# A change to a kernel

A Trainium2 kernel in raw Bass. Each change is traced through the code before it is run; then its result is given, and at the end why.

## The kernel

This version passes the check below. Parts that the changes do not touch are left out, as marked.

~~~python
from contextlib import ExitStack
import concourse.bass as bass
from concourse import mybir
from concourse.bass import ds
ALU = mybir.AluOpType
ACT = mybir.ActivationFunctionType
F32 = mybir.dt.float32
BF16 = mybir.dt.bfloat16
F32R = mybir.dt.float32r
U32 = mybir.dt.uint32
AX_X = mybir.AxisListType.X
P = 128
B, S, D = 2, 1024, 256
# ... lines 14 to 40 left out
class LayerNorm:
    def __init__(self, g, ctx, name, src, dst, dstT, banks, gain=None, bias=None):
        nc = g.nc
        self.g, self.src, self.dst, self.dstT, self.banks = g, src, dst, dstT, banks
        self.gain, self.bias = gain, bias
# ... lines 46 to 48 left out
        sb = lambda n, s: ctx.enter_context(nc.sbuf_tensor(f"{name}_{n}", s, F32))
# ... lines 50 to 66 left out
    def act(self, act):
        act.wait_ge(self.var_ready, 1)
        act.activation(self.std[:, :], self.mv[:, :, 1], ACT.Sqrt, bias=self.g.eps[:, 0:1]).then_inc(self.std_ready, 1)
        if self.dstT is None:
            return
        for t in range(NT):
# ... lines 73 to 77 left out
            else:
                for k in range(KD):
                    ins = act.activation(self.dstT[:, k, t * P:(t + 1) * P], bank[:, k * P:(k + 1) * P], ACT.Identity,
                                         bias=self.bias[:, k:k + 1], scale=self.gain[:, k:k + 1])
                ins.then_inc(self.xt_ready, 1)
    def pe(self, pe):
        for t in range(NT):
# ... lines 85 to 88 left out
            for k in range(KD):
                ins = pe.transpose(bank[:, k * P:(k + 1) * P], self.dst[:, t, k * P:(k + 1) * P], self.g.ident[:, :])
# ... lines 91 to 103 left out
def setup(g, ctx, a):
    nc = g.nc
    sb = lambda n, s, dt=F32: ctx.enter_context(nc.sbuf_tensor(n, s, dt))
    g.X = sb("X", [P, NT, D])
    g.XT = sb("XT", [P, KD, T])
    g.ident = sb("ident", [P, P])
# ... lines 110 to 113 left out
    g.PS = [g.ps[:, i, :] for i in range(8)]
    sem = g.semaphores("s_")
    x_loaded, const_chain = sem("x_loaded"), sem("const_chain")
    with nc.Block() as block:
# ... lines 118 to 122 left out
        def _(pool):
            ch = Chain(pool, const_chain)
            ch.add(pool.memset(g.ident[:, :], 0.0))
# ... lines 126 to 129 left out
            ch.add(pool.affine_select(out=g.ident[:, :], in_=g.ident[:, :], compare_op=ALU.not_equal, fill=1.0,
# ... lines 131 to 137 left out
def mamba(g, a):
    nc = g.nc
    PS = g.PS
    with ExitStack() as ctx:
        sb = lambda n, s, dt=F32: ctx.enter_context(nc.sbuf_tensor(n, s, dt))
# ... lines 143 to 192 left out
        with nc.Block() as block:
# ... lines 194 to 220 left out
            def _(pe):
# ... lines 222 to 224 left out
                for b in range(B):
# ... lines 226 to 267 left out
                    for blk in range(NBLK):
                        if blk == 0:
                            broadcast(0, 0)
                        for it in range(ITS):
# ... lines 272 to 282 left out
                            for h in range(HB):
                                ins = pe.matmul(PS[2 * c + h][:, :], g.ident[:, :], HC[:, step % RING, h * 512:(h + 1) * 512],
# ... lines 285 to 296 left out
            def _(act):
# ... lines 298 to 303 left out
                for b in range(B):
# ... lines 305 to 328 left out
                    for k in range(CI * HB):
                        act.wait_ge(dtp_ready, b * 8 + k + 1)
                        act.activation(EA(k), PS[k % 4][:, :], ACT.Abs, bias=dt_b[:, k % CI:k % CI + 1]).then_inc(abs_used, 1)
# ... lines 332 to 334 left out
                    for k in range(CI * HB):
                        act.wait_ge(exp_ready, b * 8 + k + 1)
                        act.activation(LN(k), EA(k), ACT.Ln, bias=1.0).then_inc(log_ready, 1)
# ... lines 338 to 360 left out
            def _(dve):
# ... lines 362 to 365 left out
                for b in range(B):
# ... lines 367 to 380 left out
                    for h in range(HB):
                        dve.wait_ge(xp_used, b * 2 + h + 1)
                        s = slice(h * 512, (h + 1) * 512)
# ... lines 384 to 395 left out
                    for k in range(CI * HB):
                        c, s = k % CI, slice(k // CI * 512, (k // CI + 1) * 512)
# ... lines 398 to 401 left out
                    for k in range(CI * HB):
                        c, s = k % CI, slice(k // CI * 512, (k // CI + 1) * 512)
# ... lines 404 to 410 left out
                    for blk in range(NBLK):
# ... lines 412 to 426 left out
                        for c in range(CPB):
                            for h in range(HB):
                                cc_, s = CPB * blk + c, slice(h * 512, (h + 1) * 512)
# ... lines 430 to 437 left out
NH, HD, SK = 16, 16, 77
# ... lines 439 to 444 left out
def attention(g, a, pre, sparse):
    nc = g.nc
    ps, PS = g.ps, g.PS
    with ExitStack() as ctx:
        sb = lambda n, s, dt=F32: ctx.enter_context(nc.sbuf_tensor(pre + n, s, dt))
# ... lines 450 to 505 left out
        with nc.Block() as block:
            @block.sync
            def _(sp):
                for dst, name in names:
                    src = a[name]
                    if dst.shape[0] == P and src.shape[0] == 1:
                        src = src.to_broadcast([P, src.shape[1]])
# ... lines 513 to 530 left out
            def _(pool):
# ... lines 532 to 550 left out
                if not sparse:
                    with pool.Fori(0, NT // 2) as j:
                        for u in range(2):
                            pool.wait_ge(rs_ready, 2 * j + u + 1)
                            pool.tensor_tensor(PN[:, u, :, :], PN[:, u, :, :],
                                               rs[:, u, :].unsqueeze(2).to_broadcast([P, NH, SK]),
                                               ALU.mult).then_inc(pn_ready, 1)
            @block.tensor
            def _(pe):
# ... lines 560 to 605 left out
                def transpose_weights(i):
                    pe.wait_ge(pn_ready, i + 1)
                    weights = PN[:, i % 2, :, :].rearrange("p h s -> p (h s)")
                    for h in range(2):
                        if i >= 1:
                            pe.wait_ge(pta_ready, 3 * (i - 1) + h + 1)
                        for m in range(NCH - 1):
                            ins = pe.transpose(PS[4 + h][:, m * P:(m + 1) * P], weights[:, h * HW + m * P:h * HW + (m + 1) * P],
                                               g.ident[:, :])
# ... lines 615 to 617 left out
                    for h in range(2):
                        ins = pe.transpose(PS[6][0:LASTW, h * P:(h + 1) * P], weights[:, (h + 1) * HW - LASTW:(h + 1) * HW],
                                           g.ident[:, :])
# ... lines 621 to 637 left out
                if sparse:
# ... lines 639 to 643 left out
                    pe.transpose(PS[4][0:2, 0:P], top[:, :], g.ident[:, :]).then_inc(topt_ready, 1)
# ... lines 645 to 659 left out
            def _(act):
                act.wait_ge(loaded, ALL)
                ch = Chain(act, act_chain)
                if not sparse:
                    ch.add(act.activation(LB[:, :, :], LB[:, :, :], ACT.Ln, bias=g.eps[:, 1:2]))
# ... lines 665 to 669 left out
                for k in range(KD):
                    act.wait_ge(k_ready, k + 1)
                    act.activation(KT[:, k, :], PS[4 + k][:, 0:B * SK], ACT.Identity, bias=bk[:, k:k + 1]).then_inc(kt_ready, 1)
# ... lines 673 to 675 left out
                for j in range(T // 512):
                    for f in range(KD):
                        act.wait_ge(q_ready, k + 1)
                        act.activation(QT[:, f, j * 512:(j + 1) * 512], PS[4 + k % 2][:, :], ACT.Identity,
                                       bias=bq[:, f:f + 1], scale=HD ** -0.5).then_inc(q_used, 1)
# ... lines 681 to 717 left out
            def _(dve):
# ... lines 719 to 725 left out
                for h in range(2):
                    for b in range(B):
                        dve.wait_ge(kt_ready, h + 1)
                        dve.tensor_tensor(KBD[:, h, b, :, :], KT[:, h, b * SK:(b + 1) * SK].unsqueeze(1).to_broadcast([P, HALF, SK]),
                                          hmask[:, :].unsqueeze(2).to_broadcast([P, HALF, SK]), ALU.mult).then_inc(kbd_ready, 1)
                if sparse:
# ... lines 732 to 739 left out
                    first = Z8[:, :, 0:1].to_broadcast([P, NT * NH, 8])
                    ch(dve.tensor_tensor(W8[:, :, :], Z8[:, :, :], first, ALU.subtract))
                    ch.add(dve.tensor_tensor_scan(flat(CS), flat(reset), flat(W8), 0.0, ALU.mult, ALU.add))
                    ch.add(dve.tensor_tensor(T8[:, :, :], W8[:, :, :], rank[:, :].unsqueeze(1).to_broadcast([P, NT * NH, 8]), ALU.mult))
# ... lines 744 to 761 left out
                    with dve.If(widest >= 8):
                        with dve.Fori(0, NEWTON) as it:
                            with dve.Fori(0, NT) as i:
                                thv = th[:, ds(i * NH, NH)]
                                dve.tensor_tensor(nt_d, SC[:, ds(i, 1), :, :].rearrange("p a h s -> p (a h) s"),
                                                  thv.unsqueeze(2).to_broadcast([P, NH, SK]), ALU.subtract)
# ... lines 768 to 784 left out
                if sparse:
                    def weights(i, u):
                        thv = th[:, ds(i * NH, NH)]
                        dve.tensor_tensor(PN[:, u, :, :], SC[:, ds(i, 1), :, :].rearrange("p a h s -> p (a h) s"),
                                          thv.unsqueeze(2).to_broadcast([P, NH, SK]), ALU.subtract).then_inc(pn_ready, 1)
# ... lines 790 to 802 left out
                else:
                    dve.wait_ge(lb_ready, 1)
                    def round_(n, u, scores=True, output=True):
                        dve.wait_ge(sc_ready, n + 1)
                        if scores:
                            for q in range(4):
                                ins = dve.tensor_tensor(SC[:, u, 4 * q:4 * q + 4, :], PS[q][:, 0:HW // 2].rearrange("p (h s) -> p h s", s=SK),
                                                        LB[:, ds(n, 1), :].to_broadcast([P, 4, SK]), ALU.add)
# ... lines 811 to 813 left out
                        if scores:
                            dve.wait_ge(sc_used, n + 1)
                            ch(dve.tensor_reduce(mx[:, u, :], SC[:, u, :, :], AX_X, ALU.max))
                            dve.tensor_tensor(SC[:, u, :, :], SC[:, u, :, :], mx[:, u, :].unsqueeze(2).to_broadcast([P, NH, SK]),
# ... lines 818 to 849 left out
class Router:
# ... lines 851 to 853 left out
        sb = lambda n, s, dt=F32: ctx.enter_context(nc.sbuf_tensor(pre + "r_" + n, s, dt))
        sem = g.semaphores(pre + "r_")
        self.sb = sb
# ... lines 857 to 860 left out
        self.PL = sb("PL", [P, NT, E])
# ... lines 862 to 882 left out
    def wide(self, x):
        return x.unsqueeze(2).to_broadcast([P, NT, E])
    def row(self, x):
        return x.unsqueeze(1).to_broadcast([P, NT, E])
# ... lines 887 to 901 left out
def ffn0(g, a):
    nc, PS = g.nc, g.PS
    with ExitStack() as ctx:
        sb = lambda n, s, dt=F32: ctx.enter_context(nc.sbuf_tensor("f0_" + n, s, dt))
# ... lines 906 to 910 left out
        gate, low, loc, slot, keep, gk, t1 = (sb(n, [P, NT]) for n in ("gate", "low", "loc", "slot", "keep", "gk", "t1"))
# ... lines 912 to 929 left out
        with nc.Block() as block:
# ... lines 931 to 979 left out
            def _(pe):
# ... lines 981 to 985 left out
                for e in range(E):
                    pe.wait_ge(di_loaded[e % 2], 16 * (e // 2 + 1))
                    for s in range(CB):
                        if CB * e + s >= 2:
                            pe.wait_ge(dit_ready, CB * e + s - 1)
                        for k in range(KD):
                            ins = pe.transpose(PS[s][:, k * P:(k + 1) * P], DI[:, e % 2, s, k * P:(k + 1) * P], g.ident[:, :])
# ... lines 993 to 1027 left out
            def _(dve):
# ... lines 1029 to 1045 left out
                ch(dve.scalar_tensor_tensor(slot[:, :], low[:, :], float(CAP), loc[:, :], ALU.mult, ALU.add))
                ch(dve.tensor_scalar(t1[:, :], keep[:, :], -BIG, BIG + float(E * CAP), ALU.mult, ALU.add))
                ch(dve.tensor_tensor(put[:, :], slot[:, :], t1[:, :], ALU.add))
                ch(dve.tensor_scalar(get[:, :], slot[:, :], float(E * CAP), float(E * CAP - 1), ALU.add, ALU.min))
# ... lines 1050 to 1061 left out
def ffn1(g, a):
    nc, PS = g.nc, g.PS
    I32 = mybir.dt.int32
    with ExitStack() as ctx:
        sb = lambda n, s, dt=F32: ctx.enter_context(nc.sbuf_tensor("f1_" + n, s, dt))
        sem = g.semaphores("f1_")
        WSZ = 2 * KD * F + FC * D
        PART = WSZ // 3
        W = sb("W", [P, 4 * WSZ], F32R)
# ... lines 1071 to 1093 left out
        zeroed, cleared, consts = sem("zeroed"), sem("cleared"), sem("consts")
# ... lines 1095 to 1104 left out
        with nc.Block() as block:
# ... lines 1106 to 1126 left out
            def _(pool):
                pool.memset(zeros[:, :], 0.0).then_inc(zeroed, 1)
                rt.pool(pool)
                pool.iota(blk[:, :], pattern=[[1, MB]], base=0, channel_multiplier=0,
                          allow_small_or_imprecise_dtypes=True).then_inc(consts, 1)
# ... lines 1132 to 1134 left out
                def split(e):
                    for q in range(3):
                        p = 3 * e + q
                        hi = W[:, (e % 2) * 2 * WSZ + q * PART:(e % 2) * 2 * WSZ + (q + 1) * PART]
                        lo = W[:, (e % 2) * 2 * WSZ + WSZ + q * PART:(e % 2) * 2 * WSZ + WSZ + (q + 1) * PART]
                        pool.wait_ge(w_loaded[q], 16 * (e + 1))
                        pool.tensor_tensor(hi, stage[:, q, :], zeros[:, 0:1].to_broadcast([P, PART]), ALU.add).then_inc(hi_ready, 1)
                        pool.wait_ge(hi_ready, p + 1)
                        pool.tensor_tensor(lo, stage[:, q, :], hi.bitcast(F32), ALU.subtract).then_inc(lo_ready, 1)
# ... lines 1144 to 1172 left out
            def _(pe):
# ... lines 1174 to 1177 left out
                def take_rows(k):
# ... lines 1179 to 1181 left out
                    for kd in range(KD):
                        ins = pe.transpose(PS[6][:, kd * P:(kd + 1) * P], DI[:, k % 3, kd * P:(kd + 1) * P], g.ident[:, :])
                    ins.then_inc(dtp_ready, 1)
                def products(out, hi, lo, at, n, first, last):
                    pe.matmul(out, hi, W[:, ds(at, n)], start=first, stop=False)
                    pe.matmul(out, hi, W[:, ds(at + WSZ, n)], start=False, stop=False)
                    return pe.matmul(out, lo, W[:, ds(at, n)], start=False, stop=last)
# ... lines 1189 to 1202 left out
                def turn(k):
# ... lines 1204 to 1206 left out
                    for hf in range(2):
                        for c in range(4):
                            f = 4 * hf + c
                            ins = pe.transpose(PS[7 if hf else 4][:, c * P:(c + 1) * P], HH[:, k % 2, f * P:(f + 1) * P], g.ident[:, :])
# ... lines 1211 to 1234 left out
            def _(act):
# ... lines 1236 to 1239 left out
                def rows(k):
                    act.wait_ge(dtp_ready, k + 1)
                    act.activation(DIT[:, 0, k % 2, :, :], PS[6][:, 0:D].rearrange("p (k n) -> p k n", k=KD), ACT.Copy).then_inc(dit_ready, 1)
                rows(0)
                for k in range(MB + 1):
# ... lines 1245 to 1249 left out
                    if k + 1 < MB:
                        rows(k + 1)
# ... lines 1252 to 1260 left out
            def _(dve):
# ... lines 1262 to 1311 left out
                dve.wait_ge(consts, 1)
                ch(dve.tensor_tensor(cmp[:, :, :], blk[:, :].unsqueeze(2).to_broadcast([P, MB, E]),
                                     ends[:, :].unsqueeze(1).to_broadcast([P, MB, E]), ALU.is_ge))
# ... lines 1315 to 1351 left out
NC = S // CL
PAIRS, HDW = 4, 64
# ... lines 1354 to 1365 left out
def resolvent(g, a, Hrow, XN, gamma):
    nc, PS = g.nc, g.PS
    with ExitStack() as ctx:
        sb = lambda n, s, dt=F32: ctx.enter_context(nc.sbuf_tensor("r_" + n, s, dt))
# ... lines 1370 to 1385 left out
        W = sb("W", [34, NC + 1, 4])
# ... lines 1387 to 1404 left out
        with nc.Block() as block:
            @block.sync
            def _(s):
# ... lines 1408 to 1415 left out
                for half in range(2):
                    for b in range(B):
                        lo = 64 * half + NC * b
                        s.dma_start(Q[32 * half + b:32 * half + b + 1, :, :, :, :].rearrange("a c x y z -> a c (x y z)"),
                                    MM[lo:lo + NC, :, :, :].rearrange("p x y z -> p (x y z)")).then_inc(q_loaded, 16)
                s.wait_ge(ia_ready, 1)
                for half in range(2):
                    for b in range(B):
                        lo = 64 * half + NC * b
                        s.dma_start(A0[lo:lo + NC, :], IA[32 * half + b:32 * half + b + 1, :, :]).then_inc(a0_loaded, 16)
# ... lines 1426 to 1435 left out
            def _(pe):
# ... lines 1437 to 1446 left out
                for t in range(NT):
                    ins = pe.transpose(PS[0][:, 2 * t:2 * t + 2], POT[:, t * P:(t + 1) * P], g.ident[0:2, 0:2])
# ... lines 1449 to 1455 left out
            def _(act):
# ... lines 1457 to 1460 left out
                for j in range(4):
                    act.wait_ge(pot_ready, j + 1)
                    act.activation(POT[:, j * 512:(j + 1) * 512], PS[4 + j][0:2, :], ACT.Identity, bias=b_pot[:, 0:1]).then_inc(pot_copied, 1)
                for q, t in enumerate((sp, sg)):
# ... lines 1465 to 1467 left out
                    act.activation(t[:, 3, :], t[:, 2, :], ACT.Ln, bias=1.0).then_inc(abs_out, 1)
            @block.vector
            def _(dve):
# ... lines 1471 to 1503 left out
                    ch(dve.scalar_tensor_tensor(tm[:, :, :], cur, DD[:, 0, k:k + 1], old, ALU.mult, ALU.subtract))
                    ch.add(dve.scalar_tensor_tensor(new[:, 0, :], cur[:, 1, :], nDi[:, k:k + 1], tm[:, 0, :], ALU.mult, ALU.add))
                    ch.add(dve.scalar_tensor_tensor(new[:, 1, :], cur[:, 0, :], DD[:, 1, k:k + 1], tm[:, 1, :], ALU.mult, ALU.add))
                    ch.sync()
                    if k % 8 == 7:
                        rescale(M[:, :, :, :].rearrange("p k c s -> p (k c s)"))
                dve.tensor_copy(MM[:, 0, :, :], M[:, CL % 3, :, :])
                dve.tensor_copy(MM[:, 1, :, :], M[:, (CL + 2) % 3, :, :]).then_inc(mm_ready, 1)
                dve.wait_ge(potT_ready, 1)
                ch(dve.tensor_copy(sg[:, 0, :], PS[0][:, 1:2 * NT:2]))
                softplus(sg, 1, gamma[:, :])
                dve.wait_ge(q_loaded, 64)
                dve.wait_ge(ones_ready, 2)
                for lo, hi, rev in ((0, 32, False), (32, 34, True)):
                    src = Q[lo:hi, ::-1] if rev else Q[lo:hi, :]
                    for rr, cc, comp, sign in ((0, 0, 0, 1.0), (0, 1, 1, -1.0), (1, 0, 1, 1.0), (1, 1, 0, 1.0)):
                        for x in range(2):
                            ch.add(dve.tensor_scalar(RM[lo:hi, :, x, rr, :, cc], src[:, :, x, comp, :], sign, None, ALU.mult))
                ch.add(dve.memset(W[:, :, :], 0.0))
                ch.sync()
                ch(dve.memset(W[:, 0, 0:1], 1.0))
                for j in range(NC):
                    ch(dve.tensor_tensor(wt[:, :, :], RM[:, j, :, :, :, :].rearrange("p x r s c -> p (x r) (s c)"),
                                         W[:, j, :].unsqueeze(1).to_broadcast([34, 4, 4]), ALU.mult))
                    ch(dve.tensor_reduce(W[:, j + 1, :], wt[:, :, :], AX_X, ALU.add))
                    if j % 4 == 3:
                        w = W[:, j + 1, :]
                        ch(dve.tensor_reduce(wm[:, :], w, AX_X, ALU.max, apply_absolute_value=True))
                        ch(dve.tensor_scalar(wm[:, :], wm[:, :], 1e-30, None, ALU.max))
                        ch(dve.reciprocal(wr[:, :], wm[:, :]))
                        ch(dve.tensor_scalar(w, w, wr[:, 0:1], None, ALU.mult))
                u, v = W[:, 0:NC, 0:2], W[:, 0:NC, 2:4]
                ch.add(dve.tensor_tensor(uu[:, :, :], u, u, ALU.mult))
                ch.sync()
                ch(dve.tensor_tensor(un[:, :], uu[:, :, 0], uu[:, :, 1], ALU.add))
                ch(dve.tensor_scalar(un[:, :], un[:, :], 1e-37, None, ALU.max))
                ch(dve.reciprocal(un[:, :], un[:, :]))
                for comp, p0, p1, op in ((0, (0, 0), (1, 1), ALU.add), (1, (1, 0), (0, 1), ALU.subtract)):
                    ch.add(dve.tensor_tensor(ia[:, :], v[:, :, p0[0]], u[:, :, p0[1]], ALU.mult))
                    ch.add(dve.tensor_tensor(ib[:, :], v[:, :, p1[0]], u[:, :, p1[1]], ALU.mult))
                    ch.sync()
                    ch(dve.tensor_tensor(ia[:, :], ia[:, :], ib[:, :], op))
                    ch.add(dve.tensor_tensor(IA[0:32, :, comp], ia[0:32, :], un[0:32, :], ALU.mult))
                    ch.add(dve.tensor_tensor(IA[32:34, ::-1, comp], ia[32:34, :], un[32:34, :], ALU.mult))
                    ch.sync()
                dve.sem_inc(ia_ready, 1)
                dve.wait_ge(a0_loaded, 64)
                ch(dve.tensor_tensor(AA[:, :, 0], DD[:, :, 0], A0[:, :], ALU.subtract))
                for k in range(1, CL):
                    ch(dve.tensor_tensor(sq[:, :], AA[:, :, k - 1], AA[:, :, k - 1], ALU.mult))
                    ch(dve.tensor_reduce(nrm[:, :], sq[:, :], AX_X, ALU.add))
                    ch(dve.reciprocal(rn[:, :], nrm[:, :]))
                    ch.add(dve.scalar_tensor_tensor(AA[:, 1, k:k + 1], AA[:, 1, k - 1:k], rn[:, 0:1], DD[:, 1, k:k + 1], ALU.mult, ALU.add))
                    ch(dve.tensor_tensor(sq[:, 0:1], AA[:, 0, k - 1:k], rn[:, 0:1], ALU.mult))
                    ch(dve.tensor_tensor(AA[:, 0, k:k + 1], DD[:, 0, k:k + 1], sq[:, 0:1], ALU.subtract))
                dve.sem_inc(aa_ready, 1)
                dve.wait_ge(b2_loaded, 16)
                ch(dve.tensor_tensor(s2[:, :, :], AA[0:64, :, :], B2[:, :, ::-1], ALU.add))
                ch(dve.tensor_tensor(s2[:, :, :], s2[:, :, :], Dn[0:64, :, :], ALU.subtract))
                ch(dve.tensor_tensor(GG[:, :, :], s2[:, :, :], s2[:, :, :], ALU.mult))
                ch(dve.tensor_tensor(sn[:, :], GG[:, 0, :], GG[:, 1, :], ALU.add))
                ch(dve.reciprocal(sn[:, :], sn[:, :]))
                ch.add(dve.tensor_tensor(GG[:, 0, :], s2[:, 0, :], sn[:, :], ALU.mult))
                ch.add(dve.scalar_tensor_tensor(GG[:, 1, :], s2[:, 1, :], -1.0, sn[:, :], ALU.mult, ALU.mult))
                ch.sync()
                dve.sem_inc(gg_ready, 1)
                for t in range(NT):
                    dve.wait_ge(f_ready, t + 1)
                    dve.tensor_tensor(Hrow[:, t, :], Hrow[:, t, :], PS[1 + t % 2][:, 0:D], ALU.add).then_inc(f_used, 1)
def hebbian(g, a, Hrow, XN, gamma):
    nc, PS, ps = g.nc, g.PS, g.ps
    NP = PAIRS
    with ExitStack() as ctx:
        sb = lambda n, s, dt=F32: ctx.enter_context(nc.sbuf_tensor("h_" + n, s, dt))
        sem = g.semaphores("h_")
        g2, b2 = sb("g2", [P, KD]), sb("b2", [P, KD])
        w_qkv, w_out = sb("w_qkv", [P, KD, 3 * NP * P]), sb("w_out", [P, NP, D])
        b_qk, b_v, b_out = sb("b_qk", [P, 2 * NP]), sb("b_v", [P, NP * P]), sb("b_out", [P, D])
        blockd = sb("blockd", [P, P])
        Lc, Lt = sb("Lc", [P, NT]), sb("Lt", [P, NT])
# ... lines 1584 to 1590 stand in the diff
        QS = sb("QS", [P, 2, NP, P])
        PTm = sb("PTm", [P, 2, 2 * NP, P])
        HB = sb("HB", [P, 2, NP, P])
        WS = sb("WS", [P, NP, P])
        KVm = sb("KVm", [P, NP, P])
        ln = LayerNorm(g, ctx, "h_ln", Hrow, XN, g.XT, PS[0:4], g2, b2)
        loaded, chain, act_chain, consts = sem("loaded"), sem("chain"), sem("act_chain"), sem("consts")
        lc_ready, lc_copied, lb_ready, lb_used, dm_in, dm_out, eb_ready = (
            sem(n) for n in ("lc_ready", "lc_copied", "lb_ready", "lb_used", "dm_in", "dm_out", "eb_ready"))
        bo_added, ws_clear = sem("bo_added"), sem("ws_clear")
        qk_ready, qk_used, v_ready, vv_ready, vp_ready = (sem(n) for n in ("qk_ready", "qk_used", "v_ready", "vv_ready", "vp_ready"))
        kt_ready, ks_ready, s_ready, pt_ready, qs_ready = (sem(n) for n in ("kt_ready", "ks_ready", "s_ready", "pt_ready", "qs_ready"))
        o_ready, hb_ready, kv_ready, ws_ready, y_ready, y_used = (
            sem(n) for n in ("o_ready", "hb_ready", "kv_ready", "ws_ready", "y_ready", "y_used"))
        names = [(g2[:, :], "h_g2"), (b2[:, :], "h_b2"), (w_qkv[:, :, :], "h_w_qkv"), (w_out[:, :, :], "h_w_out"),
                 (b_qk[:, :], "h_b_qk"), (b_v[:, :], "h_b_v"), (b_out[:, :], "h_b_out")]
        ALL = 16 * len(names)
        GT = 4
        with nc.Block() as block:
            @block.sync
            def _(s):
                for dst, name in names:
                    src = a[name]
                    if src.shape[0] == 1:
                        src = src.to_broadcast([P, src.shape[1]])
                    s.dma_start(dst, src).then_inc(loaded, 16)
            @block.gpsimd
# ... lines 1618 to 1628 stand in the diff
                    pool.tensor_tensor(Hrow[:, t, :], Hrow[:, t, :], b_out[:, :], ALU.add).then_inc(bo_added, 1)
                for t in range(NT):
                    r = t % 2
                    pool.wait_ge(vv_ready, t + 1)
                    if t >= 2:
                        pool.wait_ge(o_ready, t - 1)
                    v = VV[:, r, :].rearrange("p (q h e) -> p q h e", h=2, e=HDW)
# ... lines 1636 to 1645 stand in the diff
                ln.pe(pe)
                pe.matmul(PS[4][:, 0:NT], g.upper[:, :], gamma[:, :], start=True, stop=True).then_inc(lc_ready, 1)
                pe.matmul(PS[5][:, 0:NT], g.ones[:, :], gamma[:, :], start=True, stop=True).then_inc(lc_ready, 1)
                for j in range(4):
                    if j >= 2:
                        pe.wait_ge(lb_used, j - 1)
                    for c in range(4):
                        t = 4 * j + c
                        ins = pe.matmul(PS[6 + j % 2][:, c * P:(c + 1) * P], gamma[:, t:t + 1].to_broadcast([P, P]), g.upper[:, :],
# ... lines 1655 to 1666 stand in the diff
                        ins.then_inc(qk_ready, 1)
                def tile_in(t):
                    r, tt = (t // GT) % 2, t % GT
                    if t >= 1:
                        pe.wait_ge(vv_ready, t)
                    for kd in range(KD):
# ... lines 1673 to 1711 stand in the diff
                    for q in range(NP):
                        ins = pe.matmul(PS[7][:, q * P:(q + 1) * P], KS[:, r, q * P:(q + 1) * P], VV[:, r, q * P:(q + 1) * P],
                                        start=True, stop=True)
                    ins.then_inc(kv_ready, 1)
                    pe.wait_ge(hb_ready, t + 1)
                    pe.wait_ge(ks_ready, min(t + 2, NT))
                    if t == NT - 1:
                        pe.wait_ge(y_used, t)
                    for q in range(NP):
                        ins = pe.matmul(PS[3][:, 0:D], HB[:, r, q, :], w_out[:, q, :], start=(q == 0), stop=(q == NP - 1))
                    ins.then_inc(y_ready, 1)
                for t in range(NT + 1):
                    if t < NT and t % GT == 0:
                        group(t // GT)
                    if t < NT:
                        tile_in(t)
                    if t >= 1:
                        tile_out(t - 1)
            @block.scalar
            def _(act):
                ch = Chain(act, act_chain)
                act.wait_ge(loaded, ALL)
                ln.act(act)
                for q, (dst, bank) in enumerate(((Lc, 4), (Lt, 5))):
                    act.wait_ge(lc_ready, q + 1)
                    act.activation(dst[:, :], PS[bank][:, 0:NT], ACT.Copy).then_inc(lc_copied, 1)
                for j in range(4):
                    act.wait_ge(lb_ready, j + 1)
                    act.activation(EB[:, 4 * j:4 * j + 4, :], PS[6 + j % 2][:, :].rearrange("p (t n) -> p t n", n=P), ACT.Exp,
                                   scale=-DT_STEP).then_inc(eb_ready, 1)
                act.wait_ge(dm_in, 1)
                act.activation(DM[:, :, :], DM[:, :, :], ACT.Exp, scale=-DT_STEP)
                act.activation(ks[:, :], ks[:, :], ACT.Exp, scale=-DT_STEP)
                act.activation(dec[:, :], Lt[:, :], ACT.Exp, scale=-DT_STEP).then_inc(dm_out, 1)
                for t in range(NT + 1):
                    if t < NT and t % GT == 0:
# ... lines 1748 to 1754 stand in the diff
                            act.wait_ge(dm_out, 2)
                        if t >= 2:
                            act.wait_ge(kv_ready, t - 1)
                        act.activation(KS[:, t % 2, :], PS[3][:, :], ACT.Copy, scale=ks[:, t:t + 1]).then_inc(ks_ready, 1)
                    if t >= 1:
                        act.wait_ge(o_ready, t)
                        if t >= 3:
                            act.wait_ge(y_ready, t - 2)
                        act.activation(HB[:, (t - 1) % 2, :, :], PS[6][:, :].rearrange("p (q n) -> p q n", n=P), ACT.Copy).then_inc(hb_ready, 1)
            @block.vector
            def _(dve):
                ch = Chain(dve, chain)
                ln.dve(dve)
                dve.wait_ge(lc_copied, 2)
                for j in range(4):
                    dve.wait_ge(eb_ready, j + 1)
                    for c in range(4):
                        t = 4 * j + c
                        ins = dve.tensor_scalar(DM[:, t, :], PS[6 + j % 2][:, c * P:(c + 1) * P], Lc[:, t:t + 1], 0.0,
                                                ALU.subtract, ALU.max)
                    ins.then_inc(lb_used, 1)
                dve.tensor_tensor(ks[:, :], Lt[:, :], Lc[:, :], ALU.subtract).then_inc(dm_in, 1)
                dve.wait_ge(dm_out, 1)
                ch.add(dve.tensor_scalar(ks[:, :], ks[:, :], ETA, None, ALU.mult))
                ch.add(dve.tensor_scalar(DM[:, :, :], DM[:, :, :], ETA, None, ALU.mult))
                ch.sync()
# ... lines 1781 to 1787 stand in the diff
                    r = t % 2
                    dve.wait_ge(v_ready, t + 1)
                    if t >= 2:
                        dve.wait_ge(kv_ready, t - 1)
                        dve.wait_ge(vp_ready, 2 * (t - 1))
                    dve.tensor_tensor(VV[:, r, :], PS[2][:, :], b_v[:, :], ALU.add).then_inc(vv_ready, 1)
                    dve.wait_ge(s_ready, t + 1)
                    if t >= 2:
                        dve.wait_ge(o_ready, t - 1)
                    dve.tensor_tensor(PTm[:, r, :, :], ps[:, 4:6, :].rearrange("p b (h n) -> p (b h) n", n=P),
                                      DM[:, t:t + 1, :].to_broadcast([P, 2 * NP, P]), ALU.mult).then_inc(pt_ready, 1)
                def tile_out(t):
                    dve.wait_ge(kv_ready, t + 1)
                    dve.wait_ge(o_ready, t + 1)
                    if t % TB == TB - 1:
                        dve.memset(WS[:, :, :], 0.0).then_inc(ws_ready, 1)
                    else:
                        ch(dve.tensor_tensor(KVm[:, :, :], PS[7][:, :].rearrange("p (q n) -> p q n", n=P),
                                             blockd[:, :].unsqueeze(1).to_broadcast([P, NP, P]), ALU.mult))
                        dve.scalar_tensor_tensor(WS[:, :, :], WS[:, :, :], dec[:, t:t + 1], KVm[:, :, :], ALU.mult, ALU.add).then_inc(ws_ready, 1)
                    dve.wait_ge(ws_ready, t + 1)
                    dve.wait_ge(y_ready, t + 1)
                    dve.tensor_tensor(Hrow[:, t, :], Hrow[:, t, :], PS[3][:, 0:D], ALU.add).then_inc(y_used, 1)
                dve.wait_ge(bo_added, NT)
                for t in range(NT + 1):
                    if t < NT:
                        tile_in(t)
                    if t >= 1:
                        tile_out(t - 1)
def gelu_ffn(g, a, Hrow, XN):
    nc, PS = g.nc, g.PS
    with ExitStack() as ctx:
        sb = lambda n, s, dt=F32: ctx.enter_context(nc.sbuf_tensor("g_" + n, s, dt))
        sem = g.semaphores("g_")
        g3, b3 = sb("g3", [P, KD]), sb("b3", [P, KD])
        w1, w2 = sb("w1", [P, KD, F]), sb("w2", [P, FC, D])
        bf1, bf2 = sb("bf1", [P, FC]), sb("bf2", [P, D])
        GH = sb("GH", [P, 2, FC, 512])
        ln = LayerNorm(g, ctx, "g_ln", Hrow, XN, g.XT, PS[0:4], g3, b3)
        loaded, sums = sem("loaded"), sem("sums")
        h_ready, h_used, y_ready, y_used = sem("h_ready"), sem("h_used"), sem("y_ready"), sem("y_used")
        names = [(g3[:, :], "h_g3"), (b3[:, :], "h_b3"), (w1[:, :, :], "h_w_ff1"), (w2[:, :, :], "h_w_ff2"),
                 (bf1[:, :], "h_b_ff1"), (bf2[:, :], "h_b_ff2")]
        ALL = 16 * len(names)
        with nc.Block() as block:
            @block.sync
            def _(s):
                for dst, name in names:
                    src = a[name]
                    if src.shape[0] == 1:
                        src = src.to_broadcast([P, src.shape[1]])
                    s.dma_start(dst, src).then_inc(loaded, 16)
            @block.gpsimd
            def _(pool):
                pool.wait_ge(loaded, ALL)
                for t in range(NT):
                    pool.tensor_tensor(g.X[:, t, :], g.X[:, t, :], bf2[:, :], ALU.add).then_inc(sums, 1)
                for t in range(NT):
                    pool.wait_ge(sums, NT + t)
                    pool.tensor_tensor(g.X[:, t, :], g.X[:, t, :], Hrow[:, t, :], ALU.add).then_inc(sums, 1)
            @block.tensor
            def _(pe):
                ln.pe(pe)
                pe.wait_ge(loaded, ALL)
                def up(j):
                    pe.wait_ge(ln.xt_ready, 4 * (j + 1) if j else NT)
                    for f in range(FC):
                        n = FC * j + f
                        if n >= 4:
                            pe.wait_ge(h_used, n - 3)
                        for kd in range(KD):
                            ins = pe.matmul(PS[n % 4][:, :], w1[:, kd, f * P:(f + 1) * P], g.XT[:, kd, j * 512:(j + 1) * 512],
                                            start=(kd == 0), stop=(kd == KD - 1))
                        ins.then_inc(h_ready, 1)
                def down(j):
                    pe.wait_ge(h_used, FC * (j + 1))
                    for c in range(4):
                        t = 4 * j + c
                        if t >= 4:
                            pe.wait_ge(y_used, t - 3)
# ... lines 1868 to 1877 left out
            def _(act):
                act.wait_ge(loaded, ALL)
                ln.act(act)
                for n in range(4 * FC):
# ... lines 1882 to 1885 left out
                    act.activation(GH[:, j % 2, f, :], PS[n % 4][:, :], ACT.Gelu_apprx_tanh, bias=bf1[:, f:f + 1]).then_inc(h_used, 1)
# ... lines 1887 to 1907 left out
def lay_out(i):
    import numpy as np
    c = np.ascontiguousarray
    def rows(w):
# ... lines 1912 to 1916 left out
    d = {
        "x": c(i["x"].reshape(NT, P, D).transpose(1, 0, 2)),
        "m_w_in": rows(i["L0_attn_in_proj_w"].T),
        "m_w_x": rows(np.concatenate([bc, bc, bc, xp[:R]]).T),
        "m_w_dt": c(i["L0_attn_dt_proj_w"].T),
        "m_w_out": rows(i["L0_attn_out_proj_w"].T),
# ... lines 1923 to 1926 left out
        "m_A_log": rows(i["L0_attn_A_log"]),
# ... lines 1928 to 1932 left out
    for pre, lay, t in (("a0_", "L0_xattn_", True), ("a1_", "L1_xattn_", False)):
        for n in "qkvo":
            w = i[lay + "W" + n]
            d[pre + "w" + n] = rows(w.T if t else w)
# ... lines 1937 to 1940 left out
    d["f0_wg"] = rows(i["L0_ffn_wg"])
    d["f0_w1"], d["f0_w2"] = experts(i["L0_ffn_w1"]), experts(i["L0_ffn_w2"])
    d["f1_wg"] = rows(i["L1_ffn_gate_w"].T)
# ... lines 1944 to 1949 left out
    d["h_w_pot"], d["h_b_pot"] = rows(i[lay + "w_pot"]), c(i[lay + "b_pot"][:, None])
    d["h_w_bk"] = np.concatenate([i[lay + "w_bk"], i[lay + "b_bk"][None]])
    d["h_w_qkv"], d["h_w_out"] = rows(i[lay + "w_qkv"]), rows(i[lay + "w_out"])
# ... lines 1953 to 1955 left out
    d["h_w_ff1"], d["h_w_ff2"] = rows(i[lay + "w_ff1"]), rows(i[lay + "w_ff2"])
# ... lines 1957 to 1962 left out
def kernel(**inputs):
# ... lines 1964 to 1970 left out
    rows = r.results[0]["out_rows"]
    return np.ascontiguousarray(rows.transpose(1, 0, 2)).reshape(B, S, D)
~~~

## The check

Each version is built for the chip and then run in the instruction-level simulator with its race detector on. The run must end, and the outputs must be finite and agree with the reference within bounds. A version can fail by a data race, a semaphore race, a deadlock, NaN or inf, wrong values, a read of memory that it has not written, or a refusal by the build. The simulator fills memory that was never written with NaN and refuses most reads of bytes that still belong to an earlier tile.

## Change 1, to the kernel above

~~~diff
--- before.py
+++ after.py
@@ -1584,7 +1584,8 @@
         EB = sb("EB", [P, NT, P])
         DM = sb("DM", [P, NT, P])
         ks, dec = sb("ks", [P, NT]), sb("dec", [P, NT])
-        QK = sb("QK", [P, 2, 2 * NP, 512])
+        KK = sb("KK", [P, 2, NP, 512])
+        QQ = sb("QQ", [P, 2, NP, 2, 512])
         VV = sb("VV", [P, 2, NP * P])
         VP = sb("VP", [P, 2, 2 * NP, P])
         KS = sb("KS", [P, 2, NP * P])
@@ -1618,11 +1619,12 @@
             def _(pool):
                 pool.memset(blockd[:, :], 0.0).then_inc(consts, 1)
                 pool.memset(VP[:, :, :, :], 0.0).then_inc(consts, 1)
-                pool.wait_ge(consts, 2)
+                pool.memset(QQ[:, :, :, :, :], 0.0).then_inc(consts, 1)
+                pool.wait_ge(consts, 3)
                 pool.memset(blockd[0:HDW, 0:HDW], 1.0).then_inc(consts, 1)
-                pool.wait_ge(consts, 3)
+                pool.wait_ge(consts, 4)
                 pool.memset(blockd[HDW:P, HDW:P], 1.0).then_inc(consts, 1)
-                pool.wait_ge(consts, 4)
+                pool.wait_ge(consts, 5)
                 pool.wait_ge(loaded, ALL)
                 for t in range(NT):
                     pool.wait_ge(ln.xn_ready, t + 1)
@@ -1636,10 +1638,13 @@
                     vp = VP[:, r, :, :].rearrange("p (q h) e -> p q h e", h=2)
                     pool.tensor_copy(vp[:, :, 0, 0:HDW], v[:, :, 0, :]).then_inc(vp_ready, 1)
                     pool.tensor_copy(vp[:, :, 1, HDW:P], v[:, :, 1, :]).then_inc(vp_ready, 1)
-                    pool.wait_ge(qk_used, 8 * (t // GT + 1))
+                    pool.wait_ge(qk_used, 12 * (t // GT + 1))
                     pool.wait_ge(eb_ready, 4)
                     tt = t % GT
-                    pool.tensor_tensor(QS[:, r, :, :], QK[:, (t // GT) % 2, 0:NP, tt * P:(tt + 1) * P],
+                    q_of = QQ[:, (t // GT) % 2, :, :, tt * P:(tt + 1) * P]
+                    pool.tensor_tensor(QS[:, r, :, :], q_of[:, :, 0, :], q_of[:, :, 1, :], ALU.add).then_inc(qs_ready, 1)
+                    pool.wait_ge(qs_ready, 2 * t + 1)
+                    pool.tensor_tensor(QS[:, r, :, :], QS[:, r, :, :],
                                        EB[:, t:t + 1, :].to_broadcast([P, NP, P]), ALU.mult).then_inc(qs_ready, 1)
             @block.tensor
             def _(pe):
@@ -1655,12 +1660,15 @@
                                         start=True, stop=True)
                     ins.then_inc(lb_ready, 1)
                 pe.wait_ge(loaded, ALL)
+                def emptied(n):
+                    j, f = n // 8, n % 8
+                    return 12 * j + (2 * (f + 1) if f < NP else NP + f + 1)
                 def group(j):
                     pe.wait_ge(ln.xt_ready, GT * (j + 1) if j else NT)
                     for f in range(2 * NP):
                         n = 8 * j + f
                         if n >= 2:
-                            pe.wait_ge(qk_used, n - 1)
+                            pe.wait_ge(qk_used, emptied(n - 2))
                         for kd in range(KD):
                             ins = pe.matmul(PS[n % 2][:, :], w_qkv[:, kd, f * P:(f + 1) * P], g.XT[:, kd, j * 512:(j + 1) * 512],
                                             start=(kd == 0), stop=(kd == KD - 1))
@@ -1673,39 +1681,38 @@
                         ins = pe.matmul(PS[2][:, :], g.XT[:, kd, t * P:(t + 1) * P], w_qkv[:, kd, 2 * NP * P:3 * NP * P],
                                         start=(kd == 0), stop=(kd == KD - 1))
                     ins.then_inc(v_ready, 1)
-                    pe.wait_ge(qk_used, 8 * (t // GT + 1))
+                    pe.wait_ge(qk_used, 12 * (t // GT + 1))
                     if t >= 1:
                         pe.wait_ge(ks_ready, t)
                     if t >= 2:
                         pe.wait_ge(y_used, t - 1)
                     for q in range(NP):
-                        ins = pe.transpose(PS[3][:, q * P:(q + 1) * P], QK[:, r, NP + q, tt * P:(tt + 1) * P], g.ident[:, :])
+                        ins = pe.transpose(PS[3][:, q * P:(q + 1) * P], KK[:, r, q, tt * P:(tt + 1) * P], g.ident[:, :])
                     ins.then_inc(kt_ready, 1)
                     if t >= 1:
                         pe.wait_ge(pt_ready, t)
                     else:
                         pe.wait_ge(lc_copied, 2)
-                    for h in range(2 * NP):
-                        q, lo = h // 2, HDW * (h % 2)
-                        ins = pe.matmul(PS[4 + h % 2][:, q * P:(q + 1) * P], QK[lo:lo + HDW, r, NP + q, tt * P:(tt + 1) * P],
-                                        QK[lo:lo + HDW, r, q, tt * P:(tt + 1) * P], start=True, stop=True)
+                    for q in range(NP):
+                        ins = pe.matmul(PS[4 + q // 2][:, (q % 2) * 2 * P:(q % 2 + 1) * 2 * P], KK[:, r, q, tt * P:(tt + 1) * P],
+                                        QQ[:, r, q, :, tt * P:(tt + 1) * P], start=True, stop=True)
                     ins.then_inc(s_ready, 1)
                 def tile_out(t):
                     r = t % 2
                     pe.wait_ge(pt_ready, t + 1)
                     pe.wait_ge(vp_ready, 2 * (t + 1))
-                    pe.wait_ge(qs_ready, t + 1)
+                    pe.wait_ge(qs_ready, 2 * (t + 1))
                     if t >= 1:
                         pe.wait_ge(hb_ready, t)
                         pe.wait_ge(ws_ready, t)
                     else:
                         pe.wait_ge(lb_used, 4)
-                        pe.wait_ge(consts, 4)
+                        pe.wait_ge(consts, 5)
                         pe.wait_ge(ws_clear, 1)
                     for q in range(NP):
                         out = PS[6][:, q * P:(q + 1) * P]
                         for h in range(2):
-                            pe.matmul(out, VP[:, r, 2 * q + h, :], PTm[:, r, h * NP + q, :], start=(h == 0), stop=False)
+                            pe.matmul(out, VP[:, r, 2 * q + h, :], PTm[:, r, 2 * q + h, :], start=(h == 0), stop=False)
                         ins = pe.matmul(out, WS[:, q, :], QS[:, r, q, :], start=False, stop=True)
                     ins.then_inc(o_ready, 1)
                     pe.wait_ge(ks_ready, t + 1)
@@ -1748,7 +1755,15 @@
                         for f in range(2 * NP):
                             n = 8 * (t // GT) + f
                             act.wait_ge(qk_ready, n + 1)
-                            act.activation(QK[:, (t // GT) % 2, f, :], PS[n % 2][:, :], ACT.Identity, bias=b_qk[:, f:f + 1]).then_inc(qk_used, 1)
+                            slot = (t // GT) % 2
+                            if f >= NP:
+                                act.activation(KK[:, slot, f - NP, :], PS[n % 2][:, :], ACT.Identity, bias=b_qk[:, f:f + 1]).then_inc(qk_used, 1)
+                                continue
+                            if t == 0:
+                                act.wait_ge(consts, 3)
+                            for h in range(2):
+                                rows = slice(HDW * h, HDW * (h + 1))
+                                act.activation(QQ[rows, slot, f, h, :], PS[n % 2][rows, :], ACT.Identity, bias=b_qk[rows, f:f + 1]).then_inc(qk_used, 1)
                     if t < NT:
                         act.wait_ge(kt_ready, t + 1)
                         if t == 0:
@@ -1781,7 +1796,7 @@
                 ch(dve.tensor_tensor(DM[:, :, :], DM[:, :, :], g.upper[:, :].unsqueeze(1).to_broadcast([P, NT, P]), ALU.mult))
                 dve.sem_inc(dm_out, 1)
                 dve.memset(WS[:, :, :], 0.0).then_inc(ws_clear, 1)
-                dve.wait_ge(consts, 4)
+                dve.wait_ge(consts, 5)
                 dve.wait_ge(ws_clear, 1)
                 dve.wait_ge(loaded, ALL)
                 def tile_in(t):
~~~

### Trace

**1. The hunks in order.**
- Allocation: `QK` [P,2,8,512] goes; `KK` [P,2,4,512] and `QQ` [P,2,4,2,512] come.
- Pool constants: a memset of `QQ`, and the `consts` waits move up by one.
- Pool tile loop: `qk_used` threshold 12 per group; an add of the two `QQ` halves into `QS`, a wait, then an in-place multiply by `EB`; `qs_ready` rises two per tile.
- PE `group`: waits through `emptied(n - 2)`, banks 0 and 1.
- PE `tile_in`: transposes read `KK`; four 256-column matmuls go into banks 4 and 5.
- PE `tile_out`: `qs_ready` 2(t+1), `consts` 5, `PTm` index 2q+h.
- ACT: K goes to `KK`, Q in two half-partition writes to `QQ`, with a wait on `consts` 3.
- DVE: `consts` 5.

**2. Space.** `QK` was 2·8·512·4 = 32 KiB per partition. `KK` is 16 KiB and `QQ` 32 KiB, so growth is 16 KiB.
- Outer: X, XT, Hrow, XN at 16 KiB each make 64, and ident, upper and ones make about 1.5.
- Weights and biases, with blockd: 12+4+2+1+0.5 = 19.5.
- EB and DM: 16.
- VV 4, VP 8, KS 4, QS 4, PTm 8, HB 4, WS 2, KVm 2: 36.
- With the new 48 the sum is about 185 KiB.
- The SBUF page of the Trainium skill gives about 208 KiB usable. The LayerNorm allocations are left out; the visible ones (`mv`, `std`) are per-tile statistics. About 23 KiB is left for them.

**3. `consts` counting.** Pool issues blockd (1), VP (2), QQ (3), waits 3, blockd corner (4), waits 4, second corner (5), waits 5. Can a `consts >= 3` wait pass without the QQ memset? The fourth increment comes only after Pool's own wait for 3, so 3 requires all three memsets. PE and DVE wait 5, the full total. No printed line keeps a wait for the old total.

**4. Who writes the zeros of `QQ` before they are read?** ACT writes rows 0:64 of `[..., 0, :]` and rows 64:128 of `[..., 1, :]`. The opposite halves come only from the memset. ACT at t=0 does `act.wait_ge(consts, 3)` before its first write, so memset and activation are ordered, and slot 1 at t=4 is behind the same wait on ACT. PE reads after `qk_used >= 12`, which descends from ACT activations issued after that wait. Pool reads after its own `consts` 5, which also covers the rule on Q7 cores. All bytes are defined, and the zero halves are never overwritten later.

**5. `qk_used` by hand.** Per group: f=0..3 give two each, 8; f=4..7 give one each, 12.
- `emptied(0)` = 2, `emptied(3)` = 8, `emptied(4)` = 9, `emptied(7)` = 12, `emptied(8)` = 14.
- n=2 waits 2: both half reads of bank 0 are done before PE rewrites it. n=6 waits `emptied(4)` = 9. n=10 waits 14. The last, n=31, waits `emptied(29)` = 36+4+5+1 = 46, where f=5 ends at 10 within its group.
- ScalarE is a strict FIFO and is the sole incrementer, so the counts identify their instructions. For n=8, `emptied(6)` = 11 is the last reader of bank 0 in the group before.
Each bank is empty before its refill.

**6. Reuse of the `QQ` and `KK` slots.** Group 2 at t=8 rewrites slot 0. Its readers are the PE matmuls and transposes of tiles 0..3 and the Pool adds of tiles 0..3. ACT waits `qk_ready` for n=16. PE runs `group(2)` after `tile_out(6)`, which waited `qs_ready >= 14`, so Pool's tile 6 is finished. PE's own matmuls complete in program order before that increment. Group 3 at t=12 stands behind `tile_out(10)` in the same way.

**7. The two-step `QS`.** At tile t the add raises `qs_ready` to 2t+1. Pool then does `wait_ge(qs_ready, 2 * t + 1)`. Could the wait pass on earlier increments? Only 2t exist before the add, so it needs this add. The multiply makes 2t+2, and PE waits 2(t+1): at t=0 it is 2, at t=7 it is 16, at t=15 it is 32. Does the add overwrite `QS` in use? For t>=2 `pool.wait_ge(o_ready, t - 1)` says output tile t-2 is finished. Adding an exact zero half gives Q again, with both heads in their rows. The multiply is full-partition and elementwise in place on the same addresses.

**8. The score matmul.** It was a K=64 product per head; now it is K=128 with the foreign half zero. For q, columns 0:128 are head 0 and 128:256 head 1, at bank `4 + q // 2`, offset (q%2)·256. The DVE view `(b h)` indexes 4(q//2)+2(q%2)+h = 2q+h. `tile_out` reads `PTm[:, r, 2 * q + h]` with `VP[:, r, 2 * q + h]`: q=3, h=1 gives block 7, bank 5 columns 384:512, which matches. `DM` is broadcast over all eight, so no per-head factor moves. VP's index was already 2q+h by `(q h)`.

The two `start=True` matmuls sharing a bank clear bits only; neither accumulates, so the data stays. Overwriting banks 4 and 5 is guarded by `pt_ready >= t`, and `lc_copied` at t=0, as before.

**9. Operand legality.** The moving operand `QQ[:, r, q, :, ...]` is [128,2,128], 256 elements, and the output is [128,256], within one 2 KiB bank. Element counts agree although the dimensions are split differently. Whether the builder wants equal shapes is not shown, and the Trainium skill does not say; this remains a small risk. The five-dimensional memset is contiguous, with one partition dimension and four free ones; the SBUF page speaks of a 4-D element layout besides the channel count, so it fits even unmerged. The half activations have output, PSUM input and bias all starting at partition 0 or 64. `rows`, `slot` and `h` are local names, and `continue` leaves only the f iteration.

**10. Cycles.** ACT's new wait depends on Pool memsets that wait for nothing printed. PE's `tile_in` waits 12·(group+1), which ACT supplies from `group` alone. Pool needs the same count plus `vv_ready`; `tile_out` then follows. At the last group the total is 48, and 12·4 = 48 is what tile 15 asks.

**11. Weighing.** No fault was found. The riskiest new access is PE's read of `QQ` halves written only by the memset; `act.wait_ge(consts, 3)` together with `pe.wait_ge(qk_used, 12 * (t // GT + 1))` closes it. What remains is the builder's view of the two-dimensional moving operand, and the unseen LayerNorm sizes. The forecast is a pass.

Verdict before the run: it passes the check (chance of passing: 88 in 100).

### Result

The version passed the check.

## Why change 1 passed

A near version failed with a data race:

~~~text
RaceCondition: Serialization hazard (Pool instruction with Q7 core 4 reading SBUF partitions 64-79 then Pool instruction with Q7 core 0 reading SBUF partitions 64-79): the earlier instruction is Pool instruction #242 and engine Pool is only synchronized with Pool instructions through #240 when the current instruction issues; two Q7 cores both reading, or both writing, the same 16 SBUF partitions at the same time can corrupt data and hang the Pool engine (seen on trn2 hardware). Make the Pool engine wait for the earlier instruction's completion before it issues the current one.
Earlier instruction:
[cut]
~~~

From that version to this one:

~~~diff
--- before.py
+++ after.py
@@ -1642,8 +1642,9 @@
                     pool.wait_ge(eb_ready, 4)
                     tt = t % GT
-                    for h in range(2):
-                        rows = slice(HDW * h, HDW * (h + 1))
-                        pool.tensor_tensor(QS[rows, r, :, :], QQ[rows, (t // GT) % 2, :, h, tt * P:(tt + 1) * P],
-                                           EB[rows, t:t + 1, :].to_broadcast([HDW, NP, P]), ALU.mult).then_inc(qs_ready, 1)
+                    q_of = QQ[:, (t // GT) % 2, :, :, tt * P:(tt + 1) * P]
+                    pool.tensor_tensor(QS[:, r, :, :], q_of[:, :, 0, :], q_of[:, :, 1, :], ALU.add).then_inc(qs_ready, 1)
+                    pool.wait_ge(qs_ready, 2 * t + 1)
+                    pool.tensor_tensor(QS[:, r, :, :], QS[:, r, :, :],
+                                       EB[:, t:t + 1, :].to_broadcast([P, NP, P]), ALU.mult).then_inc(qs_ready, 1)
             @block.tensor
             def _(pe):
~~~

The easiest place to break was Pool's handling of a Q split over partition halves. In the near version, `for h in range(2)` issued `tensor_tensor` on `rows` 0:64 and then 64:128. Cores are counted from the operand's start partition, so in the second instruction core 0 reads partitions 64-79. In a full-width instruction core 4 reads them. The message names this pair: core 4, then core 0, with Pool synchronized only through #240 and the earlier instruction being #242. Likely #242 is one of the full-width `tensor_copy` calls into `VP` just before; the message is cut and does not name it. The printed waits between those copies and the second half are for `qk_used` and `eb_ready`, which ACT raises; none is for the completion of the copies.

The passing version reads both halves through `q_of[:, :, 0, :], q_of[:, :, 1, :]` on all partitions, so each core keeps its own 16 partitions in the copies, the add and the multiply. `pool.wait_ge(qs_ready, 2 * t + 1)` also orders the add before the in-place multiply. The add is exact because the other half of each row is zero. The half-height `blockd` memset that starts at 64 is fenced by `pool.wait_ge(consts, 4)` before it and `pool.wait_ge(consts, 5)` after it. The rule comes from the message.

On a chip. No chip run of this version is shown, and a pass in the simulator leaves that open.

The trace in hindsight. The forecast was right. Steps 4, 5, 7 and 8 carried it: zeroed halves, `emptied` counts, the `qs_ready` pair and the 2q+h layout. The recount gives the same 46 for n=31, 48 for the last group and 185 KiB. Step 7 closed the order of the add and multiply but never asked which Q7 core serves which partitions across neighbouring Pool instructions, which is where the near version failed. Step 2 rested on shapes not printed (`Hrow`, `XN`) and on left-out LayerNorm sizes. The result settles that the space suffices and that the builder takes the [128,2,128] moving operand against a flat 256-column output.

To carry over. When a change splits a Pool instruction into partition halves, count the Q7 cores from each operand's start partition and look for a completion wait between it and neighbouring Pool instructions that touch the same partitions from another start.
